# A change to a kernel

A Trainium2 kernel in raw Bass. Each change is traced through the code before it is run; then its result is given, and at the end why.

## The inputs

From the reference program:

~~~python
kernel_name = 'mk_cond_resid_d2_seqx_r4_1a945f'
~~~

The reference program's inputs, by name, type and shape:

~~~text
x: float32 [32, 256, 256]
itok_B_0_3: int32 [32]
itok_B_0_2: int32 [32]
L0_cond_lora_A: float32 [4, 16, 256]
L0_cond_lora_B: float32 [4, 256, 16]
L0_cond_lang_embed: float32 [4, 256]
L1_cond_W1: float32 [256, 64]
L1_cond_b1: float32 [64]
L1_cond_v: float32 [64]
~~~

## The kernel

This version passes the check below. Lines that stand in the diff are not repeated here, as marked.

~~~python
import concourse.bass as bass
from concourse import mybir
from contextlib import ExitStack
def lora_prompt_pool_kernel(
    nc: bass.Bass,
    x: bass.AP,
    prompt_type: bass.AP,
    language: bass.AP,
    lora_A: bass.AP,
    lora_B: bass.AP,
    lang_embed: bass.AP,
    W1: bass.AP,
    b1: bass.AP,
    v: bass.AP,
    out: bass.AP,
):
    fp32 = mybir.dt.float32
    bf16 = mybir.dt.bfloat16
    f32r = mybir.dt.float32r
    i32 = mybir.dt.int32
    ALU = mybir.AluOpType
    ACT = mybir.ActivationFunctionType
    B, S, D = x.shape
    L, R, _ = lora_A.shape
    A = W1.shape[1]
    P = 128
    NS = S // P
    ND = D // P
    NT = 3
    U = 8
    STEPS = B // U
    V = 4
    T0 = A
    REP = 3
    TL = T0 + (REP - 1) * R
    M = T0 + REP * R
    K = M + 2
    DZ = D + 2
    NEG = -1e30
    LOWEST = -3e38
    LOG2E = 1.4426950408889634
    ROUND = 12582912.0
    LN2_HI = 0.693359375
    LN2_LO = -2.12194440e-4
    LN2 = 0.6931471805599453
    NUDGE = 6e-5
    x_v = x.rearrange("b (c p) d -> b p c d", p=P)
    out_v = out.rearrange("b (c p) d -> b p c d", p=P)
    ctx = ExitStack()
    with ctx:
        def sb(name, shape, dt=fp32):
            return ctx.enter_context(nc.sbuf_tensor(name, shape, dt))
        def sem(name):
            return ctx.enter_context(nc.semaphore(name))
        x_in = sb("x_in", [P, U, NS, D])
        x1 = sb("x1", [P, B, NS, DZ])
        xT = sb("xT", [P, 2, ND, S])
        tanh = sb("tanh", [A, V, S])
        tT = sb("tT", [P, V, S], f32r)
        q = sb("q", [P, V, NS, S], f32r)
        y = sb("y", [P, V, NS, DZ])
        yh = sb("yh", [P, V, NS, DZ], f32r)
        yl = sb("yl", [P, V, NS, DZ], f32r)
        o = sb("o", [P, V, NS, D])
        wall = sb("wall", [P, L, ND, M])
        wallB = sb("wallB", [P, L, D])
        wsel = sb("wsel", [P, V, ND, M])
        wselB = sb("wselB", [P, V, D], f32r)
        mask = sb("mask", [P, NT, NS, S], bf16)
        pick = sb("pick", [P, B, P], bf16)
        picked = sb("picked", [P, B])
# ... lines 72 to 89 stand in the diff
        ids = sb("ids", [P, 2, B])
        lang_hot = sb("lang_hot", [L, B])
        part = sb("part", [P, 1])
        low = sb("low", [P, 1])
        sign = sb("sign", [P, 1])
        cnt_t = sb("cnt_t", [P, NT, NS])
        cnt = sb("cnt", [P, B, NS])
        hot = sb("hot", [P, NT, B])
        type_i = sb("type_i", [B, 1], i32)
        type_r = sb("type_r", [B, 1])
        hot_r = sb("hot_r", [B, NT])
        s_col = sb("s_col", [P, NS, B])
        n_col = sb("n_col", [P, NS, B])
        f_col = sb("f_col", [P, NS, B])
        g_col = sb("g_col", [P, NS, B])
        q_bias = sb("q_bias", [P, NS, B])
        n_row = sb("n_row", [B, S])
        pre = sb("pre", [B, S + 1])
        suf = sb("suf", [B, S + 1])
        m = sb("m", [B, 2, S])
# ... lines 110 to 123 stand in the diff
        consts = sem("consts")
        early_dve = sem("early_dve")
        link_d = sem("link_d")
        small_T = sem("small_T")
        G_ready = sem("G_ready")
        folded = sem("folded")
        lBx_ready = sem("lBx_ready")
        B_T = sem("B_T")
        wall_ready = sem("wall_ready")
        hB_ready = sem("hB_ready")
        wallB_ready = sem("wallB_ready")
        bias_L = sem("bias_L")
        bias_ready = sem("bias_ready")
        x_loaded = [sem(f"x_loaded{u}") for u in range(U)]
# ... lines 138 to 143 stand in the diff
        t_ready = sem("t_ready")
        lora_done = sem("lora_done")
        scored = sem("scored")
        x1_ready = sem("x1_ready")
        s_col_ready = sem("s_col_ready")
        s_row_done = sem("s_row_done")
        f_ready = sem("f_ready")
        g_ready = sem("g_ready")
        max_ready = sem("max_ready")
        arg_ready = sem("arg_ready")
        q_ready = sem("q_ready")
        y_ready = sem("y_ready")
        yh_ready = sem("yh_ready")
        yl_ready = sem("yl_ready")
# ... lines 158 to 164 stand in the diff
        def exists(i, u, ahead):
            return not isinstance(i, int) or 0 <= i * U + u + ahead < B
        def reused(i, u, slots):
            return not isinstance(i, int) or i * U + u >= slots
        def over(eng, body):
            for u in range(U):
                body(0, u)
            with eng.Fori(1, STEPS - 1) as i:
                for u in range(U):
                    body(i, u)
            for u in range(U):
                body(STEPS - 1, u)
# ... lines 177 to 183 stand in the diff
            def load(i, u):
                b = i * U + u
                if reused(i, u, U):
                    sp.wait_ge(x1_ready, b - U + 1)
                sp.dma_start(x_in[:, u, :, :], x_v[bass.ds(b, 1), :, :, :].rearrange("b p c d -> (b p) c d")
                             ).then_inc(x_loaded[u], 16)
            over(sp, load)
            def store(i, u):
                b = i * U + u
                sp.wait_ge(o_ready, b + 1)
                sp.dma_start(out_v[bass.ds(b, 1), :, :, :].rearrange("b p c d -> (b p) c d"), o[:, u % V, :, :]
                             ).then_inc(stored[u % V], 16)
            over(sp, store)
            for k in range(V):
                sp.wait_ge(stored[k], 16 * (B // V))
        @block.gpsimd
        def _(pool):
            nc.gpsimd.memset(ones[:], 1.0).then_inc(consts, 1)
            pool.wait_ge(consts, 1)
# ... lines 203 to 225 stand in the diff
                    nc.gpsimd.iota(cnt_t[:, t, c:c + 1], pattern=[[0, 1]], base=base, channel_multiplier=step,
                                   allow_small_or_imprecise_dtypes=True)
            for c in range(NS):
                for t, compare, base, step in ((0, ALU.is_ge, -c * P, 1), (1, ALU.is_ge, c * P, -1),
                                               (2, ALU.not_equal, c * P, -1)):
                    nc.gpsimd.affine_select(out=mask[:, t, c, :], in_=mask[:, t, c, :], compare_op=compare, fill=NEG,
                                            base=base, pattern=[[step, S]], channel_multiplier=-step)
            nc.gpsimd.memset(x1[:, :, :, D:DZ], 1.0).then_inc(consts, 1)
            def select(i, u):
# ... lines 235 to 248 stand in the diff
                pool.wait_ge(yh_ready, b + 1)
                if reused(i, u, V):
                    pool.wait_ge(pooled, b - V + 1)
                nc.gpsimd.tensor_tensor(yl[:, u % V, :, :], y[:, u % V, :, :], yh[:, u % V, :, :].bitcast(fp32), ALU.subtract
                                        ).then_inc(yl_ready, 1)
# ... lines 254 to 291 stand in the diff
                if reused(i, u, 2):
                    pe.wait_ge(xT_ready, b - 1)
                for c in range(ND):
                    for s in range(NS):
                        last = nc.tensor.transpose(xT_ps[u % 2][:, c * S + s * P:c * S + (s + 1) * P],
                                                   x_in[:, u, s, c * P:(c + 1) * P], ident[:])
                last.then_inc(transposed, 1)
            def project(i, u):
                b = i * U + u
                pe.wait_ge(xT_ready, b + 1)
                pe.wait_ge(w_selected, b + 1)
                if reused(i, u, 2):
                    pe.wait_ge(tanh_ready, b - 1)
                    pe.wait_ge(t_ready, b - 1)
                for c in range(ND):
                    last = nc.tensor.matmul(proj_ps[u % 2][0:M, 0:S], wsel[:, u % V, c, :],
                                            xT[:, u % 2, c, :], start=(c == 0), stop=(c == ND - 1))
                last.then_inc(projected, 1)
# ... lines 310 to 315 stand in the diff
                    last = nc.tensor.matmul(lora_ps[u % 2][:, s * D:(s + 1) * D], tT[T0:K, u % V, s * P:(s + 1) * P],
                                            wselB[T0:K, u % V, :], start=True, stop=True)
                last.then_inc(lora_done, 1)
                pe.wait_ge(tanh_ready, b + 1)
                for s in range(NS):
# ... lines 321 to 327 stand in the diff
                project(i, u)
                if exists(i, u, -2):
                    finish(*at(i, u, -2))
            over(pe, step)
            finish(STEPS - 1, U - 2)
            finish(STEPS - 1, U - 1)
            pe.wait_ge(s_col_ready, 1)
            for s in range(NS):
                last = nc.tensor.transpose(work_ps[0:B, s * P:(s + 1) * P], s_col[:, s, :], ident[:])
            last.then_inc(s_row_done, 1)
            pe.wait_ge(max_ready, 1)
            def argument(i, u):
                b = i * U + u
                kind = pe.value_load(ids_i[0:1, 1, bass.ds(b, 1)], min_val=0, max_val=NT - 1)
                if reused(i, u, 2):
                    pe.wait_ge(q_ready, b - 1)
                nc.tensor.matmul(arg_ps[u % 2][:, :], identb[:],
                                 mask[:, bass.ds(kind, 1), :, :].rearrange("p a c n -> p (a c n)"),
                                 start=True, stop=False)
                for s in range(NS):
                    last = nc.tensor.matmul(arg_ps[u % 2][:, s * S:(s + 1) * S],
                                            pick[:, bass.ds(b, 1), :].rearrange("p a n -> p (a n)"),
                                            parts[:], start=False, stop=(s == NS - 1))
                last.then_inc(arg_ready, 1)
            def pool_rows(i, u):
                b = i * U + u
                pe.wait_ge(q_ready, b + 1)
                pe.wait_ge(yl_ready, b + 1)
                if reused(i, u, 2):
                    pe.wait_ge(o_ready, b - 1)
# ... lines 358 to 364 stand in the diff
            def row_step(i, u):
                if exists(i, u, 1):
                    argument(*at(i, u, 1))
                pool_rows(i, u)
            over(pe, row_step)
# ... lines 370 to 388 stand in the diff
            last.then_inc(hB_ready, 1)
# ... lines 390 to 401 stand in the diff
                if reused(i, u, V):
                    act.wait_ge(scored, b - V + 1)
# ... lines 404 to 410 stand in the diff
                narrow(i, u)
            over(act, step)
            act.wait_ge(f_ready, 1)
# ... lines 414 to 420 stand in the diff
            def powers(i, u):
                b = i * U + u
                act.wait_ge(arg_ready, b + 1)
                if reused(i, u, V):
                    act.wait_ge(pooled, b - V + 1)
                for s in range(NS):
                    last = nc.scalar.activation(q[:, u % V, s, :], arg_ps[u % 2][:, s * S:(s + 1) * S], ACT.Exp,
                                                bias=q_bias[:, s, bass.ds(b, 1)], scale=LN2)
                last.then_inc(q_ready, 1)
            high_y(0, 0)
            high_y(0, 1)
            def row_step(i, u):
                powers(i, u)
                if exists(i, u, 2):
                    high_y(*at(i, u, 2))
            over(act, row_step)
        @block.vector
        def _(dve):
            chain = [0]
            def link(ins):
                chain[0] += 1
                ins.then_inc(link_d, 1)
                dve.wait_ge(link_d, chain[0])
            W = work_ps
            nc.vector.memset(tT[T0:P, :, :].bitcast(fp32), 1.0)
            nc.vector.memset(pre[:, 0:1], LOWEST)
            nc.vector.memset(suf[:, S:S + 1], LOWEST)
# ... lines 448 to 476 stand in the diff
                part_n = slice(n * 2 * D, (n + 1) * 2 * D)
# ... lines 478 to 483 stand in the diff
                nc.vector.tensor_tensor(tT[TL:M, u % V, :], proj_ps[u % 2][TL:M, 0:S], tT[TL:M, u % V, :].bitcast(fp32),
                                        ALU.subtract).then_inc(t_ready, 1)
            def add_lora(i, u):
                b = i * U + u
                dve.wait_ge(lora_done, b + 1)
                nc.vector.tensor_tensor(x1[:, bass.ds(b, 1), :, 0:D].rearrange("p a c d -> p (a c) d"),
# ... lines 490 to 501 stand in the diff
            link(nc.vector.tensor_scalar(n_col[:], s_col[:], LOG2E, ROUND, ALU.mult, ALU.add))
            link(nc.vector.tensor_scalar(n_col[:], n_col[:], ROUND, None, ALU.subtract))
# ... lines 504 to 567 stand in the diff
    import numpy as _np
    import concourse.bacc as _bacc
    from concourse import mybir as _mybir
    from concourse.bass_utils import run_bass_kernel_spmd as _run
    nc = _bacc.Bacc("TRN2", target_bir_lowering=False, num_devices=1)
    arrays, args = {}, []
    for name in _INS:
        a = _np.ascontiguousarray(inputs[name])
        arrays[f"in_{name}"] = a
        args.append(nc.dram_tensor(f"in_{name}", a.shape, _mybir.dt.from_np(a.dtype), kind="ExternalInput").ap())
    out = nc.dram_tensor("out", inputs["x"].shape, _mybir.dt.float32, kind="ExternalOutput").ap()
    lora_prompt_pool_kernel(nc, *args, out)
    r = _run(nc, [arrays], core_ids=[0])
    return r.results[0]["out"]
~~~

## The check

Each version is built for the chip and then run in the instruction-level simulator with its race detector on. The run must end, and the outputs must be finite and agree with the reference within bounds. A version can fail by a data race, a semaphore race, a deadlock, NaN or inf, wrong values, a read of memory that it has not written, or a refusal by the build. The simulator fills memory that was never written with NaN and refuses most reads of bytes that still belong to an earlier tile.

## Change 1, to the kernel above

~~~diff
--- before.py
+++ after.py
@@ -72,18 +72,18 @@
         ident = sb("ident", [P, P])
         identb = sb("identb", [P, P], bf16)
         ones = sb("ones", [P, P])
-        lA = sb("lA", [R, L, D])
         lAn = sb("lAn", [L * R, D])
         lB = sb("lB", [P, L * ND, R])
         lBx = sb("lBx", [P, L * ND, P])
         hB = sb("hB", [P, L * D], f32r)
         rB = sb("rB", [P, L * D])
         w1 = sb("w1", [P, ND, A])
-        G = sb("G", [R, L, A])
+        own = sb("own", [L * R, L])
+        G = sb("G", [L * R, L, A])
         b1r = sb("b1r", [1, A])
         v_sb = sb("v_sb", [A, 1])
         emb = sb("emb", [L, D])
-        embT = sb("embT", [P, L, ND])
+        embT = sb("embT", [P, ND * L])
         biasL = sb("biasL", [L, A])
         bias = sb("bias", [A, B])
         ids_i = sb("ids_i", [P, 2, B], i32)
@@ -110,14 +110,15 @@
         parts = sb("parts", [P, S], bf16)
         zc = sb("zc", [P, 2, NS])
         rz = sb("rz", [P, 2, NS])
-        bank = [ctx.enter_context(nc.psum_tensor(f"bank{i}", [P, 512], fp32)) for i in range(8)]
+        psum = ctx.enter_context(nc.psum_tensor("psum", [P, 8, 512], fp32))
+        bank = [psum[:, i, :] for i in range(8)]
         xT_ps = [bank[0], bank[1]]
         proj_ps = [bank[2], bank[3]]
         lora_ps = [bank[4], bank[5]]
         score_ps = bank[6]
         work_ps = bank[7]
         arg_ps = [bank[0], bank[1]]
-        pool_ps = [[bank[2], bank[3]], [bank[4], bank[5]]]
+        pool_ps = [psum[:, 2:4, :], psum[:, 4:6, :]]
         core_loaded = sem("core_loaded")
         more_loaded = sem("more_loaded")
         ident_ready = sem("ident_ready")
@@ -138,6 +139,7 @@
         transposed = sem("transposed")
         xT_ready = sem("xT_ready")
         w_selected = sem("w_selected")
+        b_selected = sem("b_selected")
         projected = sem("projected")
         tanh_ready = sem("tanh_ready")
         th_ready = sem("th_ready")
@@ -158,7 +160,7 @@
         pooled = sem("pooled")
         o_ready = sem("o_ready")
         stored = [sem(f"stored{k}") for k in range(V)]
-        N_CORE, N_MORE = 6, 4
+        N_CORE, N_MORE = 5, 5
         block = ctx.enter_context(nc.Block())
         def at(i, u, ahead):
             return i + (u + ahead) // U, (u + ahead) % U
@@ -177,7 +179,8 @@
         @block.sync
         def _(sp):
             for dst, src in (
-                (lAn[:], lora_A.rearrange("l r d -> (l r) d")),
+                (lB[:, 0:L, :], lora_B[:, 0:P, :].rearrange("l p r -> p l r")),
+                (lB[:, L:2 * L, :], lora_B[:, P:2 * P, :].rearrange("l p r -> p l r")),
                 (w1[:], W1.rearrange("(c p) a -> p c a", p=P)),
             ):
                 sp.dma_start(dst, src).then_inc(core_loaded, 16)
@@ -203,23 +206,28 @@
             for dst in (ident, identb):
                 nc.gpsimd.affine_select(out=dst[:], in_=ones[:], compare_op=ALU.is_equal, fill=0.0, base=0,
                                         pattern=[[-1, P]], channel_multiplier=1).then_inc(ident_ready, 1)
+            nc.gpsimd.affine_select(out=own[:], in_=ones[0:L * R, 0:L], compare_op=ALU.is_ge, fill=0.0, base=0,
+                                    pattern=[[-R, L]], channel_multiplier=1).then_inc(consts, 1)
+            pool.wait_ge(consts, 2)
+            nc.gpsimd.affine_select(out=own[:], in_=own[:], compare_op=ALU.is_ge, fill=0.0, base=R - 1,
+                                    pattern=[[R, L]], channel_multiplier=-1).then_inc(ident_ready, 1)
             nc.gpsimd.iota(part[:], pattern=[[0, 1]], base=0, channel_multiplier=1,
                            allow_small_or_imprecise_dtypes=True)
             nc.gpsimd.memset(low[:], 0.0)
             nc.gpsimd.memset(mask[:], 0.0)
             nc.gpsimd.memset(parts[:], 0.0).then_inc(consts, 1)
-            pool.wait_ge(consts, 2)
+            pool.wait_ge(consts, 3)
             nc.gpsimd.affine_select(out=low[:], in_=low[:], compare_op=ALU.not_equal, fill=1.0, base=-(K - 1),
                                     pattern=[[0, 1]], channel_multiplier=1).then_inc(consts, 1)
-            pool.wait_ge(consts, 3)
+            pool.wait_ge(consts, 4)
             nc.gpsimd.affine_select(out=sign[:], in_=ones[:, 0:1], compare_op=ALU.is_ge, fill=0.0, base=-(T0 + R),
                                     pattern=[[0, 1]], channel_multiplier=1).then_inc(consts, 1)
-            pool.wait_ge(consts, 4)
+            pool.wait_ge(consts, 5)
             nc.gpsimd.affine_select(out=sign[:], in_=sign[:], compare_op=ALU.is_ge, fill=0.0, base=T0 + 2 * R - 1,
                                     pattern=[[0, 1]], channel_multiplier=-1).then_inc(consts, 1)
-            pool.wait_ge(consts, 5)
+            pool.wait_ge(consts, 6)
             nc.gpsimd.tensor_tensor(low[:], low[:], sign[:], ALU.add).then_inc(consts, 1)
-            pool.wait_ge(consts, 6)
+            pool.wait_ge(consts, 7)
             nc.gpsimd.tensor_scalar(sign[:], low[:], -2.0, 1.0, ALU.mult, ALU.add).then_inc(consts, 1)
             for c in range(NS):
                 for t, base, step in ((0, c * P + 1, 1), (1, S - c * P, -1), (2, S - 1, 0)):
@@ -235,14 +243,11 @@
                 b = i * U + u
                 lang = pool.value_load(ids_i[0:1, 0, bass.ds(b, 1)], min_val=0, max_val=L - 1)
                 if reused(i, u, V):
-                    pool.wait_ge(lora_done, b - V + 1)
-                nc.gpsimd.tensor_copy(wsel[:, u % V, :, :], wall[:, bass.ds(lang, 1), :, :].rearrange("p a c n -> p (a c) n"))
-                if isinstance(i, int) and i == 0 and u == 0:
-                    pool.wait_ge(wallB_ready, 1)
-                nc.gpsimd.tensor_copy(wselB[:, u % V, :], wallB[:, bass.ds(lang, 1), :].rearrange("p a n -> p (a n)")
+                    pool.wait_ge(projected, b - V + 1)
+                nc.gpsimd.tensor_copy(wsel[:, u % V, :, :], wall[:, bass.ds(lang, 1), :, :].rearrange("p a c n -> p (a c) n")
                                       ).then_inc(w_selected, 1)
             pool.wait_ge(more_loaded, 16 * N_MORE)
-            pool.wait_ge(wall_ready, 1)
+            pool.wait_ge(wall_ready, 2)
             over(pool, select)
             def low_y(i, u):
                 b = i * U + u
@@ -254,38 +259,6 @@
             over(pool, low_y)
         @block.tensor
         def _(pe):
-            W = work_ps
-            pe.wait_ge(core_loaded, 16 * N_CORE)
-            pe.wait_ge(ident_ready, 2)
-            for c in range(ND):
-                nc.tensor.transpose(W[:, 64 * c:64 * c + L * R], lAn[:, c * P:(c + 1) * P], ident[0:L * R, 0:L * R])
-                nc.tensor.transpose(W[:, 128 + L * c:128 + L * (c + 1)], emb[:, c * P:(c + 1) * P], ident[0:L, 0:L])
-            for l in range(L):
-                for c in range(ND):
-                    last = nc.tensor.matmul(W[0:R, 192 + A * l:192 + A * (l + 1)], lB[:, l * ND + c, :], w1[:, c, :],
-                                            start=(c == 0), stop=(c == ND - 1))
-            last.then_inc(small_T, 1)
-            pe.wait_ge(G_ready, 1)
-            for l in range(L):
-                for c in range(ND):
-                    last = nc.tensor.matmul(bank[2][:, (l * ND + c) * A:(l * ND + c + 1) * A], lA[:, l, c * P:(c + 1) * P],
-                                            G[:, l, :], start=True, stop=True)
-            last.then_inc(folded, 1)
-            pe.wait_ge(lBx_ready, 1)
-            pe.wait_ge(more_loaded, 16 * N_MORE)
-            for c in range(ND):
-                nc.tensor.matmul(bank[3][0:L, 0:A], embT[:, :, c], w1[:, c, :], start=(c == 0), stop=False)
-            nc.tensor.matmul(bank[3][0:L, 0:A], ones[0:1, 0:L], b1r[:], start=False, stop=True).then_inc(bias_L, 1)
-            pe.wait_ge(lBx_ready, 1)
-            for l in range(L):
-                for c in range(ND):
-                    last = nc.tensor.transpose(bank[4 + l // 2][:, (l % 2) * D + c * P:(l % 2) * D + (c + 1) * P],
-                                               lBx[:, l * ND + c, :], ident[:])
-            last.then_inc(B_T, 1)
-            pe.wait_ge(bias_L, 2)
-            nc.tensor.matmul(bank[6][0:A, 0:B], biasL[:], lang_hot[:], start=True, stop=True).then_inc(bias_L, 1)
-            pe.wait_ge(wallB_ready, 1)
-            pe.wait_ge(bias_ready, 1)
             def transpose(i, u):
                 b = i * U + u
                 pe.wait_ge(x_loaded[u], 16 * (i + 1))
@@ -310,6 +283,7 @@
             def finish(i, u):
                 b = i * U + u
                 pe.wait_ge(t_ready, b + 1)
+                pe.wait_ge(b_selected, b + 1)
                 if reused(i, u, 2):
                     pe.wait_ge(x1_ready, b - 1)
                 for s in range(NS):
@@ -321,7 +295,34 @@
                     last = nc.tensor.matmul(score_ps[:, bass.ds(b * NS + s, 1)], tanh[:, u % V, s * P:(s + 1) * P],
                                             v_sb[:], start=True, stop=True)
                 last.then_inc(scored, 1)
+            W = work_ps
+            pe.wait_ge(core_loaded, 16 * N_CORE)
+            pe.wait_ge(ident_ready, 3)
+            for c in range(ND):
+                nc.tensor.matmul(W[0:L * R, 192:192 + A], lB[:, c * L:(c + 1) * L, :].rearrange("p l r -> p (l r)"), w1[:, c, :],
+                                 start=(c == 0), stop=(c == ND - 1))
+            for c in range(ND):
+                nc.tensor.transpose(W[:, 64 * c:64 * c + L * R], lAn[:, c * P:(c + 1) * P], ident[0:L * R, 0:L * R])
+                last = nc.tensor.transpose(W[:, 128 + L * c:128 + L * (c + 1)], emb[:, c * P:(c + 1) * P], ident[0:L, 0:L])
+            last.then_inc(small_T, 1)
             transpose(0, 0)
+            pe.wait_ge(G_ready, 1)
+            for c in range(ND):
+                last = nc.tensor.matmul(bank[2 + c][:, 0:L * A], lAn[:, c * P:(c + 1) * P],
+                                        G[:].rearrange("k l a -> k (l a)"), start=True, stop=True)
+            last.then_inc(folded, 1)
+            pe.wait_ge(more_loaded, 16 * N_MORE)
+            pe.wait_ge(lBx_ready, 1)
+            for c in range(ND):
+                nc.tensor.matmul(bank[6][0:L, B:B + A], embT[:, c * L:(c + 1) * L], w1[:, c, :], start=(c == 0), stop=False)
+            nc.tensor.matmul(bank[6][0:L, B:B + A], ones[0:1, 0:L], b1r[:], start=False, stop=True).then_inc(bias_L, 1)
+            for l in range(L):
+                for c in range(ND):
+                    last = nc.tensor.transpose(bank[4 + l // 2][:, (l % 2) * D + c * P:(l % 2) * D + (c + 1) * P],
+                                               lBx[:, c * L + l, :], ident[:])
+            last.then_inc(B_T, 1)
+            pe.wait_ge(bias_L, 2)
+            nc.tensor.matmul(bank[6][0:A, 0:B], biasL[:], lang_hot[:], start=True, stop=True).then_inc(bias_L, 1)
             def step(i, u):
                 if exists(i, u, 1):
                     transpose(*at(i, u, 1))
@@ -358,7 +359,7 @@
                 for j in range(NS):
                     for s in range(NS):
                         for k, part_y in enumerate((yh, yl)):
-                            last = nc.tensor.matmul(pool_ps[u % 2][j][:, 0:DZ], q[:, u % V, s, j * P:(j + 1) * P],
+                            last = nc.tensor.matmul(pool_ps[u % 2][:, j, 0:DZ], q[:, u % V, s, j * P:(j + 1) * P],
                                                     part_y[:, u % V, s, :], start=(s + k == 0), stop=(s + k == NS))
                 last.then_inc(pooled, 1)
             argument(0, 0)
@@ -370,19 +371,30 @@
         @block.scalar
         def _(act):
             for dst, src in (
-                (lB[:], lora_B.rearrange("l (c p) r -> p (l c) r", p=P)),
-                (lA[:], lora_A.rearrange("l r d -> r l d")),
+                (lAn[:], lora_A.rearrange("l r d -> (l r) d")),
                 (emb[:], lang_embed),
-                (v_sb[:], v.rearrange("(a o) -> a o", o=1)),
             ):
                 act.dma_start(dst, src).then_inc(core_loaded, 16)
             for dst, src in (
                 (ids_i[:, 0, :], language.rearrange("(a n) -> a n", a=1).to_broadcast([P, B])),
                 (b1r[:], b1.rearrange("(o a) -> o a", o=1)),
+                (v_sb[:], v.rearrange("(a o) -> a o", o=1)),
                 (ids_i[:, 1, :], prompt_type.rearrange("(a n) -> a n", a=1).to_broadcast([P, B])),
                 (type_i[:], prompt_type.rearrange("(n a) -> n a", a=1)),
             ):
                 act.dma_start(dst, src).then_inc(more_loaded, 16)
+            def copy_xT(i, u):
+                b = i * U + u
+                act.wait_ge(transposed, b + 1)
+                if reused(i, u, 2):
+                    act.wait_ge(projected, b - 1)
+                nc.scalar.copy(xT[:, u % 2, :, :].rearrange("p c n -> p (c n)"), xT_ps[u % 2][:]).then_inc(xT_ready, 1)
+            act.wait_ge(small_T, 1)
+            for k in range(REP):
+                last = nc.scalar.copy(wall[:, :, :, A + k * R:A + (k + 1) * R],
+                                      work_ps[:, 0:128].rearrange("p (c l r) -> p l c r", c=ND, l=L))
+            last.then_inc(wall_ready, 1)
+            copy_xT(0, 0)
             act.wait_ge(B_T, 1)
             for n in range(L // 2):
                 last = nc.scalar.copy(hB[:, n * 2 * D:(n + 1) * 2 * D], bank[4 + n][:])
@@ -390,12 +402,6 @@
             act.wait_ge(bias_L, 3)
             nc.scalar.copy(bias[:], bank[6][0:A, 0:B]).then_inc(bias_ready, 1)
             act.wait_ge(bias_ready, 1)
-            def copy_xT(i, u):
-                b = i * U + u
-                act.wait_ge(transposed, b + 1)
-                if reused(i, u, 2):
-                    act.wait_ge(projected, b - 1)
-                nc.scalar.copy(xT[:, u % 2, :, :].rearrange("p c n -> p (c n)"), xT_ps[u % 2][:]).then_inc(xT_ready, 1)
             def narrow(i, u):
                 b = i * U + u
                 act.wait_ge(projected, b + 1)
@@ -404,7 +410,6 @@
                 nc.scalar.copy(tT[T0:M, u % V, :], proj_ps[u % 2][T0:M, 0:S]).then_inc(th_ready, 1)
                 nc.scalar.activation(tanh[:, u % V, :], proj_ps[u % 2][0:A, 0:S], ACT.Tanh,
                                      bias=bias[:, bass.ds(b, 1)]).then_inc(tanh_ready, 1)
-            copy_xT(0, 0)
             def step(i, u):
                 if exists(i, u, 1):
                     copy_xT(*at(i, u, 1))
@@ -414,7 +419,7 @@
             nc.scalar.activation(g_col[:], f_col[:], ACT.Exp).then_inc(g_ready, 1)
             def high_y(i, u):
                 b = i * U + u
-                act.wait_ge(y_ready, b + 1)
+                act.wait_ge(y_ready, (b + 1) * NS)
                 if reused(i, u, V):
                     act.wait_ge(pooled, b - V + 1)
                 nc.scalar.copy(yh[:, u % V, :, :], y[:, u % V, :, :]).then_inc(yh_ready, 1)
@@ -448,29 +453,27 @@
             link(nc.vector.memset(lBx[:], 0.0))
             dve.wait_ge(ident_ready, 2)
             link(nc.vector.tensor_tensor(picked[:], ident[:, 0:B], ident[:, B:2 * B], ALU.add))
-            link(nc.vector.tensor_tensor(picked[:], picked[:], ident[:, 2 * B:3 * B], ALU.add))
             nc.vector.tensor_scalar(pick[:], picked[:].rearrange("p (b a) -> p b a", a=1).to_broadcast([P, B, P]),
                                     -1.0, None, ALU.mult).then_inc(early_dve, 1)
             dve.wait_ge(small_T, 1)
-            nc.vector.tensor_copy(G[:].rearrange("r l a -> r (l a)"), W[0:R, 192:192 + L * A]).then_inc(G_ready, 1)
-            for k in range(REP):
-                nc.vector.tensor_copy(wall[:, :, :, A + k * R:A + (k + 1) * R],
-                                      W[:, 0:128].rearrange("p (c l r) -> p l c r", c=ND, l=L))
-            link(nc.vector.tensor_copy(embT[:], W[:, 128:128 + ND * L].rearrange("p (c l) -> p l c", c=ND)))
+            dve.wait_ge(ident_ready, 3)
+            for l in range(L):
+                last = nc.vector.tensor_scalar(G[:, l, :], W[0:L * R, 192:192 + A], own[:, l:l + 1], None, ALU.mult)
+            last.then_inc(G_ready, 1)
+            link(nc.vector.tensor_copy(embT[:], W[:, 128:128 + ND * L]))
             for k in range(REP):
                 nc.vector.tensor_copy(lBx[:, :, T0 + k * R:T0 + (k + 1) * R], lB[:])
-            nc.vector.tensor_copy(lBx[:, :, M:K], embT[:].rearrange("p l (c a) -> p (l c) a", a=1).to_broadcast([P, L * ND, 2])
+            nc.vector.tensor_copy(lBx[:, :, M:K], embT[:].rearrange("p (k a) -> p k a", a=1).to_broadcast([P, L * ND, 2])
                                   ).then_inc(lBx_ready, 1)
             dve.wait_ge(folded, 1)
             for l in range(L):
-                last = nc.vector.tensor_tensor(wall[:, l, :, 0:A], bank[2][:, l * ND * A:(l + 1) * ND * A].rearrange("p (c a) -> p c a", c=ND),
-                                               w1[:], ALU.add)
+                last = nc.vector.tensor_tensor(wall[:, l, :, 0:A], psum[:, 2:4, l * A:(l + 1) * A], w1[:], ALU.add)
             last.then_inc(wall_ready, 1)
             dve.wait_ge(more_loaded, 16 * N_MORE)
             link(nc.vector.tensor_copy(ids[:], ids_i[:]))
             dve.wait_ge(bias_L, 1)
-            nc.vector.tensor_copy(biasL[:], bank[3][0:L, 0:A])
-            dve.wait_ge(consts, 8)
+            nc.vector.tensor_copy(biasL[:], bank[6][0:L, B:B + A])
+            dve.wait_ge(consts, 9)
             nc.vector.tensor_scalar(lang_hot[:], ids[0:L, 0, :], part[0:L, :], None, ALU.is_equal).then_inc(bias_L, 1)
             dve.wait_ge(hB_ready, 1)
             for n in range(L // 2):
@@ -478,6 +481,26 @@
                 link(nc.vector.tensor_scalar(rB[:, part_n], bank[4 + n][:], low[:], None, ALU.mult))
             nc.vector.scalar_tensor_tensor(wallB[:].rearrange("p l d -> p (l d)"), hB[:].bitcast(fp32),
                                            sign[:], rB[:], ALU.mult, ALU.add).then_inc(wallB_ready, 1)
+            link(nc.vector.tensor_copy(type_r[:], type_i[:]))
+            for t in range(NT):
+                nc.vector.tensor_single_scalar(hot[:, t, :], ids[:, 1, :], float(t), op=ALU.is_equal)
+                link(nc.vector.tensor_single_scalar(hot_r[:, t:t + 1], type_r[:], float(t), op=ALU.is_equal))
+            for t in range(NT):
+                for c in range(NS):
+                    if t == 0:
+                        last = nc.vector.tensor_scalar(cnt[:, :, c], hot[:, t, :], cnt_t[:, t, c:c + 1], None, ALU.mult)
+                    else:
+                        last = nc.vector.scalar_tensor_tensor(cnt[:, :, c], hot[:, t, :], cnt_t[:, t, c:c + 1],
+                                                              cnt[:, :, c], ALU.mult, ALU.add)
+                link(last)
+            def select_B(i, u):
+                b = i * U + u
+                lang = dve.value_load(ids_i[0:1, 0, bass.ds(b, 1)], min_val=0, max_val=L - 1)
+                if reused(i, u, V):
+                    dve.wait_ge(lora_done, b - V + 1)
+                nc.vector.tensor_copy(wselB[:, u % V, :], wallB[:, bass.ds(lang, 1), :].rearrange("p a n -> p (a n)")
+                                      ).then_inc(b_selected, 1)
+            dve.wait_ge(wallB_ready, 1)
             def low_t(i, u):
                 b = i * U + u
                 dve.wait_ge(th_ready, b + 1)
@@ -490,12 +513,19 @@
                                         lora_ps[u % 2][:].rearrange("p (c d) -> p c d", c=NS),
                                         x_in[:, u, :, :], ALU.add).then_inc(x1_ready, 1)
             def step(i, u):
+                select_B(i, u)
                 low_t(i, u)
                 if exists(i, u, -2):
                     add_lora(*at(i, u, -2))
             over(dve, step)
             add_lora(STEPS - 1, U - 2)
             add_lora(STEPS - 1, U - 1)
+            def weigh(i, u, s):
+                b = i * U + u
+                if s == 0 and reused(i, u, V):
+                    dve.wait_ge(yl_ready, b - V + 1)
+                nc.vector.tensor_scalar(y[:, u % V, s, :], x1[:, bass.ds(b, 1), s, :].rearrange("p a d -> p (a d)"),
+                                        g_col[:, s, bass.ds(b, 1)], None, ALU.mult).then_inc(y_ready, 1)
             dve.wait_ge(scored, B)
             nc.vector.tensor_copy(s_col[:], score_ps[:, 0:B * NS].rearrange("p (b s) -> p s b", s=NS)).then_inc(s_col_ready, 1)
             dve.wait_ge(s_col_ready, 1)
@@ -504,64 +534,55 @@
             link(nc.vector.scalar_tensor_tensor(f_col[:], n_col[:], -LN2_HI, s_col[:], ALU.mult, ALU.add))
             nc.vector.scalar_tensor_tensor(f_col[:], n_col[:], -LN2_LO, f_col[:], ALU.mult, ALU.add).then_inc(f_ready, 1)
             nc.vector.tensor_scalar(q_bias[:], n_col[:], LN2, NUDGE, ALU.mult, ALU.add)
-            link(nc.vector.tensor_copy(type_r[:], type_i[:]))
-            for t in range(NT):
-                nc.vector.tensor_single_scalar(hot[:, t, :], ids[:, 1, :], float(t), op=ALU.is_equal)
-                link(nc.vector.tensor_single_scalar(hot_r[:, t:t + 1], type_r[:], float(t), op=ALU.is_equal))
             dve.wait_ge(s_row_done, 1)
             link(nc.vector.tensor_scalar(n_row[:], work_ps[0:B, 0:S], LOG2E, ROUND, ALU.mult, ALU.add))
             link(nc.vector.tensor_scalar(n_row[:], n_row[:], ROUND, None, ALU.subtract))
-            link(nc.vector.tensor_tensor_scan(pre[:, 1:S + 1], n_row[:], n_row[:], LOWEST, ALU.max, ALU.max))
+            nc.vector.tensor_tensor_scan(pre[:, 1:S + 1], n_row[:], n_row[:], LOWEST, ALU.max, ALU.max)
             link(nc.vector.tensor_tensor_scan(suf[:, S - 1::-1], n_row[:, ::-1], n_row[:, ::-1], LOWEST, ALU.max, ALU.max))
-            link(nc.vector.tensor_tensor(m[:, 0, :], pre[:, 0:S], suf[:, 1:S + 1], ALU.max))
-            link(nc.vector.tensor_scalar(m[:, 1, :], m[:, 0, :], hot_r[:, 2:3], None, ALU.mult))
-            link(nc.vector.scalar_tensor_tensor(m[:, 0, :], pre[:, 1:S + 1], hot_r[:, 0:1], m[:, 1, :], ALU.mult, ALU.add))
-            link(nc.vector.scalar_tensor_tensor(m[:, 1, :], suf[:, 0:S], hot_r[:, 1:2], m[:, 0, :], ALU.mult, ALU.add))
+            nc.vector.tensor_tensor(m[:, 0, :], pre[:, 0:S], suf[:, 1:S + 1], ALU.max).then_inc(link_d, 1)
+            chain[0] += 1
+            dve.wait_ge(g_ready, 1)
+            weigh(0, 0, 0)
+            dve.wait_ge(link_d, chain[0])
+            nc.vector.tensor_scalar(m[:, 1, :], m[:, 0, :], hot_r[:, 2:3], None, ALU.mult).then_inc(link_d, 1)
+            chain[0] += 1
+            weigh(0, 0, 1)
+            dve.wait_ge(link_d, chain[0])
+            nc.vector.scalar_tensor_tensor(m[:, 0, :], pre[:, 1:S + 1], hot_r[:, 0:1], m[:, 1, :], ALU.mult, ALU.add
+                                           ).then_inc(link_d, 1)
+            chain[0] += 1
+            weigh(0, 1, 0)
+            dve.wait_ge(link_d, chain[0])
+            nc.vector.scalar_tensor_tensor(m[:, 1, :], suf[:, 0:S], hot_r[:, 1:2], m[:, 0, :], ALU.mult, ALU.add
+                                           ).then_inc(link_d, 1)
+            chain[0] += 1
+            weigh(0, 1, 1)
+            dve.wait_ge(link_d, chain[0])
             link(nc.vector.tensor_copy(parts[0:B, :], m[:, 1, :]))
-            link(nc.vector.tensor_tensor(m[:, 0, :], m[:, 1, :], parts[0:B, :], ALU.subtract))
-            link(nc.vector.tensor_copy(parts[B:2 * B, :], m[:, 0, :]))
-            link(nc.vector.tensor_copy(m[:, 1, :], parts[B:2 * B, :]))
-            nc.vector.tensor_tensor(parts[2 * B:3 * B, :], m[:, 0, :], m[:, 1, :], ALU.subtract).then_inc(max_ready, 1)
-            def weigh(i, u):
-                b = i * U + u
-                if reused(i, u, V):
-                    dve.wait_ge(yl_ready, b - V + 1)
-                for s in range(NS):
-                    last = nc.vector.tensor_scalar(y[:, u % V, s, :], x1[:, bass.ds(b, 1), s, :].rearrange("p a d -> p (a d)"),
-                                                   g_col[:, s, bass.ds(b, 1)], None, ALU.mult)
-                last.then_inc(y_ready, 1)
-            dve.wait_ge(g_ready, 1)
-            weigh(0, 0)
-            weigh(0, 1)
-            for c in range(NS):
-                link(nc.vector.tensor_scalar(cnt[:, :, c], hot[:, 0, :], cnt_t[:, 0, c:c + 1], None, ALU.mult))
-                for t in range(1, NT):
-                    link(nc.vector.scalar_tensor_tensor(cnt[:, :, c], hot[:, t, :], cnt_t[:, t, c:c + 1],
-                                                        cnt[:, :, c], ALU.mult, ALU.add))
+            nc.vector.tensor_tensor(parts[B:2 * B, :], m[:, 1, :], parts[0:B, :], ALU.subtract).then_inc(max_ready, 1)
             chain0 = chain[0]
             def output(i, u):
                 b = i * U + u
                 k = u % 2
                 n = b * 2 + chain0
                 dve.wait_ge(pooled, b + 1)
-                for j in range(NS):
-                    last = nc.vector.tensor_tensor(zc[:, k, j:j + 1], pool_ps[k][j][:, D:D + 1], cnt[:, bass.ds(b, 1), j], ALU.mult)
-                last.then_inc(link_d, 1)
+                nc.vector.tensor_tensor(zc[:, k, :], pool_ps[k][:, :, D], cnt[:, bass.ds(b, 1), :].rearrange("p a c -> p (a c)"),
+                                        ALU.mult).then_inc(link_d, 1)
+                if exists(i, u, 2):
+                    weigh(*at(i, u, 2), 0)
                 dve.wait_ge(link_d, n + 1)
                 nc.vector.reciprocal(rz[:, k, :], zc[:, k, :]).then_inc(link_d, 1)
+                if exists(i, u, 2):
+                    weigh(*at(i, u, 2), 1)
                 dve.wait_ge(link_d, n + 2)
                 if reused(i, u, V):
                     dve.wait_ge(stored[u % V], i * (16 * U // V) + 16 * (u // V))
                 for j in range(NS):
-                    last = nc.vector.scalar_tensor_tensor(o[:, u % V, j, :], pool_ps[k][j][:, 0:D], rz[:, k, j:j + 1],
+                    last = nc.vector.scalar_tensor_tensor(o[:, u % V, j, :], pool_ps[k][:, j, 0:D], rz[:, k, j:j + 1],
                                                           x1[:, bass.ds(b, 1), j, 0:D].rearrange("p a d -> p (a d)"),
                                                           ALU.mult, ALU.add)
                 last.then_inc(o_ready, 1)
-            def row_step(i, u):
-                if exists(i, u, 2):
-                    weigh(*at(i, u, 2))
-                output(i, u)
-            over(dve, row_step)
+            over(dve, output)
 _INS = ['x', 'itok_B_0_2', 'itok_B_0_3', 'L0_cond_lora_A', 'L0_cond_lora_B', 'L0_cond_lang_embed',
         'L1_cond_W1', 'L1_cond_b1', 'L1_cond_v']
 def kernel(**inputs):
~~~

### Trace

1. Hunks, in order.
 - Buffers: `lA` is dropped and `own` [L*R, L] added; `G` becomes [L*R, L, A]; `embT` becomes flat (c l).
 - PSUM: one `psum` [P, 8, 512]; `bank[i]` and `pool_ps` become slices of it.
 - Semaphores: `b_selected` added; `N_CORE, N_MORE = 5, 5`.
 - sync: `lB` is loaded in two halves, order (c l). Pool: builds `own`, renumbers `consts`, and `select` fills only `wsel`.
 - PE: the prologue moves after the helper definitions, folds with K = L*R, and puts the bias rows in bank 6; `finish` waits `b_selected`.
 - ACT: writes the LoRA columns of `wall`; `copy_xT(0, 0)` comes earlier; `high_y` waits `(b + 1) * NS`.
 - DVE: masked `G`, `cnt` built earlier, `select_B`, `weigh` per half, two-part `parts`, fused `zc`.

2. Sizes. `W[:, 0:128]` split (c l r) with blocks of 64 gives ND = 2 and L*R = 64. Two D-wide blocks per bank and banks 4 and 5 fit D = 256, L = 4, R = 16. The old `bank[2]` held L*ND*A columns, so A = 64 fits (K = 114). Old `parts[2 * B:3 * B]` with U = 8 fits B = 32. NS = 2 and S = 256 follow from `arg_ps`. These values are inferred from layout.

3. Load counts. The core loads are lB, lB, w1 on sync and lAn, emb on ACT: five. The others are ids language, b1r, v_sb, ids type, type_i: five. Every wait is for the full total (80), so no partial count is trusted. `v_sb` moved to `more_loaded`; PE waits for that before any `finish`. Closed.

4. `own`. The first select keeps k - 16l >= 0, the second 15 - k + 16l >= 0, so it is the indicator of row block l. Between them stands `pool.wait_ge(consts, 2)`: ones gives 1, the first select 2. Then parts 3, low 4, sign 5 and 6, low 7, sign 8, the x1 memset 9. Each pool wait is for the preceding value, and DVE waits `consts, 9`. `ident_ready` gets ident, identb, own: 3, all from Pool; DVE waits 3 before reading `own`.

5. Fold algebra. `lB[:, c*L:(c+1)*L, :]` against `w1[:, c, :]` gives `W[0:64, 192:256]`, row l*R+r. That group closes before the transposes of the same bank, so a transpose clearing bits harms no open sum. G keeps only its own l block, so `lAn` chunk c times G gives column (l a) in bank 2+c. DVE reads `psum[:, 2:4, l*A:(l+1)*A]`, shape [P, 2, 64], adding `w1`: the same shape. The lB, lBx and embT index is c*L+l everywhere, including `lBx[:, c * L + l, :]` and the `embT` bias operand. Values hold.

6. Who fills `wall` before Pool reads it? ACT writes columns A to M, DVE 0 to A, each incrementing `wall_ready`; Pool waits 2. Either engine may come first, but 2 needs both, so no ambiguous wait.

7. Bank 7 after `small_T`. ACT: `act.wait_ge(small_T, 1)`, then three copies from `work_ps[:, 0:128]`. DVE: `dve.wait_ge(small_T, 1)`, then G from `W[0:64, 192:256]` and embT from `W[:, 128:136]`. Nothing orders them. Is this a race? They are reads at disjoint columns, with no writer: PE next writes bank 7 at the s_col transposes, after `lBx_ready`, `wall_ready` through `w_selected`, and the rest. No byte can change. However, the Trainium skill's PSUM page says two engines on one bank and quadrant collide on silicon, two reads included, returning wrong data. Whether the simulator counts a read against a read as a bank conflict is not shown by the code. This stays open as a risk.

8. Other banks. Bank 6: PE writes B:B+A, DVE reads after `bias_L` 1, PE writes 0:B after 2, ACT reads after 3. PE's wait on `bias_ready` is gone; scores overwrite columns 0 upward. But a score matmul waits `tanh_ready, b + 1`, and ACT issues tanh after `act.wait_ge(bias_ready, 1)`, so the bias read is over. Banks 4 and 5: PE's wait on `wallB_ready` is gone, but `finish` waits `b_selected`, issued after DVE's own `wallB_ready` wait, which follows both the hB and rB reads. Banks 2 and 3: project waits `w_selected`, hence `wall_ready` 2. Bank 0: `transpose(0, 0)` is alone there and `copy_xT` waits `transposed`.

9. Weight slots. `wsel` slot u%4 is refilled after `projected, b - 3`; only project reads it. `wselB` is refilled by DVE after `lora_done, b - 3`. Cycle? At b = 4, DVE waits for lora 0, done in PE step 2 by finish(0), needing t_ready 1, b_selected 1 and tanh_ready 1, all from step 0. At a middle b = 12, lora 8 is in PE step 10; finish(8) needs x1_ready 7, from add_lora(6) in DVE step 8. Project(10) needs t_ready 9, from DVE step 8. No cycle. At the end, `finish(STEPS - 1, U - 1)` needs b_selected 32, and DVE issues 32.

10. Row statistics. `pre`'s scan lost its link, but `suf` follows it on DVE and is linked. The skill's ScalarE/VectorE queues are strict FIFO, and the later instruction's completion increment stands behind the earlier one, as for the other `last.then_inc` groups. Neither scan reads the other. The four m steps each increment `link_d`, `chain` follows by hand, and the wait precedes the reader. `weigh(0, *, *)` touches only y, x1, g_col, after `g_ready`.

11. Two-part split. `n_row` holds rounded integers, so a bf16 head plus bf16 remainder covers 16 bits, ample for these exponents. `picked` has ident blocks 0 and B, matching `parts[0:B]` and `parts[B:2 * B]`; the remaining rows stay zero. Both subtract inputs start at partition 0.

12. `cnt`: hot's writer precedes the linked hot_r; each t's accumulations wait for the link of the t before. For t = 1, c = 0 the earlier write is covered by the link. cnt_t is covered by `consts, 9`.

13. Row loop. y_ready increments: 4 before the loop, 2 per output. high_y(b+2) waits 2b+6; DVE has 4+2(b+1) = 2b+6 inside output(b). Output(0) waits pooled 1, which needs q 0 and yl 0, both available: ACT ran `powers(0)` before `high_y(2)`. PE's argument(1) precedes pool_rows(0). At b = 10, weigh(12) waits yl_ready 9, and yl 8 is long past. At b = 30 and 31 `exists` stops weigh; y_ready ends at 64, as high_y(31) needs. Only s = 0 waits for slot reuse; s = 1 follows it on the same engine. `link_d` still rises by two per output, matching `n = b * 2 + chain0`.

14. Operands. `pool_ps[k][:, :, D]` and the cnt slice are both [P, 2]; only one is in PSUM. Its writers are the matmuls over `0:DZ`, awaited by `pooled`, and PE reuses the pair after `o_ready, b - 1`. GpSimd touches no PSUM. x1's ones columns are covered by `consts, 9`. SBUF shrinks.

15. Weighing: data flow, counts, slots and lifetimes all close. The riskiest new access is the unordered pair of bank 7 reads in step 7; bytes are safe because PE's next write there is ordered behind both readers. The remaining doubt is a read-against-read bank check. The forecast is a pass.

Verdict before the run: it passes the check (chance of passing: 77 in 100).

### Result

The version failed with a data race.

~~~text
PsumBankConflict: PSUM bank conflict (core 0): Activation READ(psum) and the earlier DVE READ(psum) both use PSUM bank 7, partitions 0-31, and nothing orders them: the earlier instruction is DVE instruction #8 and engine Activation is only synchronized with DVE instructions through #0.
Prior Instruction I-2968 : DVE TensorScalarPtr out=[dt.float32@G_set+64:[[256, 64], [1, 64]]] in=[dt.float32@psum_set+3776:[[4096, 64], [1, 64]], dt.float32@own_set+1:[[4, 64], [1, 1]]] op0=AluOpType.mult reverse0=False op1=AluOpType.bypass reverse1=False apply_transpose=False is_tensor_scalar_addr=False is_scalar_tensor_tensor=False is_tensor_tensor_scan=False negate_second_output=False 
Current Instruction I-2411 : ACT TensorCopy wait:S[small_T]>=1 out=[dt.float32@wall_set+64:[[896, 128], [112, 8], [1, 16]]] in=[dt.float32@psum_set+3584:[[4096, 128], [16, 4], [64, 2], [1, 16]]] 
~~~

## Trying a fix

Step 7 found it: the Activation read from psum_set+3584 into `wall` and DVE's #8, the G read from +3776, share bank 7, partitions 0-31. ACT must follow both DVE reads; `lBx_ready` comes after the linked `embT` copy.

~~~diff
--- before.py
+++ after.py
@@ -391,4 +391,5 @@
                 nc.scalar.copy(xT[:, u % 2, :, :].rearrange("p c n -> p (c n)"), xT_ps[u % 2][:]).then_inc(xT_ready, 1)
             act.wait_ge(small_T, 1)
+            act.wait_ge(lBx_ready, 1)
             for k in range(REP):
                 last = nc.scalar.copy(wall[:, :, :, A + k * R:A + (k + 1) * R],
~~~

DVE raises `lBx_ready` once, after its G and `embT` reads of bank 7, so ACT's three copies now follow both. No cycle appears: DVE reaches that increment on `small_T` and `ident_ready` without needing ACT, and PE reaches `transpose(0, 0)` without needing ACT's `wall` columns. No count or space changes. The remaining doubt is a later fault that this stop hid, such as one in `select_B` or the row loop; a pass is likely. Chance of passing: 82 in 100.

The patched version passed the check.

The run confirms that ordering ACT behind both DVE reads passes the check; it was not run on a chip. The patch cures the fault, but ACT also waits for the `lBx` writes, so the overlap with them is given up. DVE could instead wait for `wall_ready` 1 before G; that version was not run. "without needing ACT" is too wide: `small_T` needs ACT's `lAn` and `emb` loads, issued before the new wait.

## Why change 1 failed

The rule is the one on the Trainium skill's PSUM page: two engines on one bank and 32-partition quadrant at the same time collide, reads against reads and disjoint columns included. In the kernel before the change, VectorE did all these reads itself, so they were not reads by two engines; the change moved the `wall` copies to ScalarE, and nothing ordered them with VectorE's reads.

A chip is exposed too: that page measures ScalarE-read with VectorE-read raising `PSUM_COLLISION` (status 1004) with mostly wrong data when the accesses overlap. Whether these reads overlap in time on a chip was not run.

The trace in hindsight. Step 7 found the pair and then left it "open as a risk" because the checker's treatment was unknown. The page's rule, which the step itself cites, covers reads, and the check runs with a race detector; together with the two bare `small_T` waits, that was reason enough to forecast a failure. Step 7's "No byte can change" and step 15's "bytes are safe" judged the bytes stored in the bank only, whereas the page says colliding readers mostly get wrong data.

The patched version passed, so the check found no second fault behind this one.

To carry over. When a change leaves two engines accessing one PSUM bank and quadrant, look for an order between the accesses, by a semaphore directly or through other engines, even if both only read and their columns are disjoint.
